# A change to a kernel

A Trainium2 kernel in raw Bass. Each change is traced through the code before it is run; then its result is given, and at the end why.

## The inputs

From the reference program:

~~~python
kernel_name = 'mk_adj_resnorm_d2_adj_r2_d921f2'
~~~

The reference program's inputs, by name, type and shape:

~~~text
x: float32 [16, 512, 128]
adj: float32 [512, 512]
L0_gnn_Wg0: float32 [128, 128]
L0_gnn_bg0: float32 [128]
L0_gnn_Wg1: float32 [128, 128]
L0_gnn_bg1: float32 [128]
L0_gnn_Wih: float32 [4, 512, 128]
L0_gnn_Whh: float32 [4, 512, 128]
L0_gnn_bih: float32 [4, 512]
L0_gnn_bhh: float32 [4, 512]
L1_gnn_W_lin: float32 [128, 128]
L1_gnn_W_val: float32 [128, 128]
L1_gnn_a: float32 [4, 32]
L1_gnn_W_out: float32 [128, 128]
L1_gnn_src: int32 [256]
L1_gnn_dst: int32 [256]
~~~

## The kernel

This version passes the check below. Parts that the changes do not touch are left out, as marked.

~~~python
import concourse.bass as bass
from concourse import mybir
from contextlib import ExitStack
B, T, D = 16, 512, 128
G = 4
ITERS = B // G
NC = T // 128
HEADS, E = 4, 256
EC = E // 128
SKIPS = 4
R, Q = 12, 43
RFULL = T - R * (Q - 1)
CUT = RFULL * Q
W = 2 * G * Q
W4 = 3 * (G // 2) * Q
EPS = 1e-5
LOG_EPS = 1e-8
SLOPE = 0.2
FAR = 3e38
GI, GF, GG, GO = range(4)
C_ID, C_MASK, C_NODE, C_NROW, C_IOTA, C_EDGE, C_ONES, C_EALL, C_END = (
    0, 128, 192, 196, 708, 964, 966, 1094, 1606)
def lstm_jobs():
    jobs = [(1, 0, s, s % 3) for s in range(6)]
# ... lines 25 to 27 left out
LSTM = lstm_jobs()
NL = len(LSTM)
def width(job):
    return W4 if job[0] == 4 else W
def gates_of(job):
    return [GI, GG, GO] if job[1] == 0 else [GI, GG, GF, GO]
def done_before(n):
    p, t, k, _ = LSTM[n]
    if p == 1:
        return 0
    last = {2: (1, 0, 2 * k + 1), 3: (2, 1, k + 1), 4: (3, 2, 1)}[p]
    return 1 + next(m for m, j in enumerate(LSTM) if j[:3] == last)
def last_user(n):
    return next((m for m in range(n - 1, -1, -1) if LSTM[m][3] == LSTM[n][3]), None)
# ... lines 42 to 78 stand in the diff
                     f"Y{_k}": ("z2_ready", 4, 2 * _k + 2), f"H{_k}": ("h2_ready", 8, 4 * _k + 4),
# ... lines 80 to 85 stand in the diff
    f32, f32r, i32 = mybir.dt.float32, mybir.dt.float32r, mybir.dt.int32
    ALU, ACT, AX = mybir.AluOpType, mybir.ActivationFunctionType, mybir.AxisListType
    HI, LO = 0, 1
    ctx = ExitStack()
    with ctx:
        def sb(name, shape, dt=f32):
            return ctx.enter_context(nc.sbuf_tensor(name, shape, dt))
        def sem(name):
            return ctx.enter_context(nc.semaphore(name))
        adj_s = sb("adj_s", [128, 2, NC, T], f32r)
        wg_s = sb("wg_s", [128, 2, 2, D], f32r)
        wa_s = sb("wa_s", [128, 2, 3, D], f32r)
        wl_s = sb("wl_s", [128, 2, 2, SKIPS, 4 * D], f32r)
        sel_g = sb("sel_g", [128, NC, 2 * E], f32r)
        sel_s = sb("sel_s", [128, EC, T], f32r)
        br_t = sb("br_t", [128, T])
        b1_t = sb("b1_t", [128, D])
        lbias = sb("lbias", [128, 2, SKIPS, 4])
        ident = sb("ident", [128, 128])
        eall = sb("eall", [16, G, 128])
        a_blk = sb("a_blk", [128, G, 16])
        log_b = sb("log_b", [16, E])
        seg = sb("seg", [16, 4, E])
        half_c = sb("half_c", [128, 1])
        eps8 = sb("eps8", [128, 1])
        x_in = sb("x_in", [128, 2, NC, D])
        buf_a = sb("buf_a", [128, 2, G, T], f32r)
        buf_b = sb("buf_b", [128, 2, G, T], f32r)
        h_t = sb("h_t", [128, 2, R, G, Q], f32r)
        gates = sb("gates", [128, 3, 4, W])
        cell = sb("cell", [128, 3, W])
        rec = sb("rec", [128, 3, 2, W], f32r)
        hn = sb("hn", [128, G, T])
        res = sb("res", [128, G, NC, D])
        buf_c = sb("buf_c", [128, 2, G, T], f32r)
        buf_d = sb("buf_d", [128, 2, G, T], f32r)
        stats = sb("stats", [128, G * NC, 6])
        mv = sb("mv", [128, G * NC, 2])
# ... lines 124 to 131 stand in the diff
                 "q_full q_scaled v_full v_copied lrelu_ready sc_full shifted exp_done attn_ready ab_full "
                 "m_ready m_hi m_split mw_full mw_hi mw_ready out_full out_ready "
                 "n_summed out_summed ones_r dve_chain").split()
        S = {n: sem(n) for n in names}
        block = ctx.enter_context(nc.Block())
        def need(eng, name, value):
            if not isinstance(value, int) or value > 0:
                eng.wait_ge(S[name], value)
        def in_order(eng, handle):
            for job, g in BEFORE + body(0):
                handle(job, g, g)
            with eng.Fori(1, ITERS - 1) as i:
                for job, off in BODY:
                    handle(job, i + off, 1 + off)
# ... lines 146 to 152 stand in the diff
        def toks(hl, job, step=None):
            p, t, k, _ = job
            t = t if step is None else step
            if p == 1:
# ... lines 157 to 162 left out
            return h_t[:, hl, t:t + 9:4, h * k:h * k + h, :].rearrange("p r b q -> p r (b q)")
        def cols(ap, job):
            n = 3 if job[0] == 4 else 2
            return ap[:, 0:width(job)].rearrange("p (r c) -> p r c", r=n)
# ... lines 167 to 204 stand in the diff
                        sp.wait_ge(S["out_ready"], 2 * (it - 1) + k + 1)
                        sp.dma_start(out[it - 1, :, pair], res[:, pair, :, :]).then_inc(S[f"st_out{k}"], 16)
                        sp.wait_ge(S[f"st_out{k}"], 16 * it)
                    sp.dma_start(res[:, pair, :, :], x[it, :, pair]).then_inc(S[f"ld_res{k}"], 16)
            for k in range(2):
                pair = slice(2 * k, 2 * k + 2)
                sp.wait_ge(S["out_ready"], 2 * (ITERS - 1) + k + 1)
                sp.dma_start(out[ITERS - 1, :, pair], res[:, pair, :, :]).then_inc(S[f"st_out{k}"], 16)
            for k in range(2):
# ... lines 214 to 224 stand in the diff
                        pool.wait_ge(S["x_hi"], 4 * i + b + 1)
                        pool.tensor_tensor(buf_a[:, LO, b, :], flat(x_in[:, b % 2]), buf_a[:, HI, b, :].bitcast(f32),
                                           ALU.subtract).then_inc(S["x_ready"], 1)
                elif job == "K":
                    pool.wait_ge(S["h_ready"], NL * i + NL)
                    need(pool, "m_split", 2 * i)
                    for b in range(G):
                        for r0, r1, c, q in pieces(b):
# ... lines 233 to 238 stand in the diff
                    r = rstd[:, 8 * k:8 * k + 8]
                    pool.tensor_tensor(r, r, half_c[:, 0:1].broadcast_to([128, 8]), ALU.pow)\
                        .then_inc(S["rstd_ready"], 1)
                elif job in ("A0", "A1"):
                    for b in PAIR[job]:
                        pool.wait_ge(S["x1_hi"], 4 * i + b + 1)
                        pool.tensor_tensor(buf_c[:, LO, b, :], flat(res[:, b]), buf_c[:, HI, b, :].bitcast(f32),
                                           ALU.subtract).then_inc(S["x1_ready"], 1)
                elif job in ("AB0", "AB1"):
                    k = int(job[2])
                    pool.wait_ge(S["m_hi"], 2 * i + k + 1)
                    pool.tensor_tensor(buf_c[:, LO, k, :], hn[:, 2 + k, :], buf_c[:, HI, k, :].bitcast(f32),
                                       ALU.subtract).then_inc(S["m_split"], 1)
# ... lines 252 to 284 stand in the diff
                        act.activation(buf_a[:, HI, b, :], flat(x_in[:, b % 2]), ACT.Copy).then_inc(S["x_hi"], 1)
                elif kind == "U":
                    for b in PAIR[job]:
                        act.wait_ge(S["u_full"], 4 * i + b + 1)
                        act.activation(buf_b[:, HI, b, :], bank(job, like, b % 2), ACT.Copy).then_inc(S["u_hi"], 1)
                elif kind == "Z":
                    for b in PAIR[job]:
                        act.wait_ge(S["z_sum"], 4 * i + b + 1)
                        act.activation(buf_a[:, HI, b, :], bank(job, like, b % 2), ACT.Relu).then_inc(S["z_hi"], 1)
                elif kind == "Y":
                    for b in PAIR[job]:
# ... lines 296 to 303 stand in the diff
                                           bank(job, like, b % 2)[:, c].rearrange("p (r q) -> p r q", q=q),
                                           ACT.Relu).then_inc(S["h2_hi"], 1)
                elif isinstance(job, int):
                    p, _, _, s = LSTM[job]
                    w = width(LSTM[job])
                    before = last_user(job)
                    for n, g in enumerate(gates_of(LSTM[job])):
# ... lines 311 to 317 stand in the diff
                    act.activation(gates[:, s, GG, 0:w], cell[:, s, 0:w], ACT.Tanh).then_inc(S["tanh_done"], 1)
                elif kind == "A":
                    for b in PAIR[job]:
                        act.wait_ge(S["x1_norm"], 4 * i + b + 1)
                        need(act, "out_full", 4 * i)
                        act.activation(buf_c[:, HI, b, :], flat(res[:, b]), ACT.Copy).then_inc(S["x1_hi"], 1)
                elif kind == "GX":
                    for b in PAIR[job]:
                        act.wait_ge(S["gx_full"], 4 * i + b + 1)
                        act.activation(buf_d[:, HI, b, :], bank(job, like, b % 2), ACT.Copy).then_inc(S["gx_hi"], 1)
                elif kind == "Q":
                    for k in range(2):
                        act.wait_ge(S["q_full"], 2 * i + k + 1)
                        act.activation(hn[:, k, :], bank(job, like, k), ACT.Copy, scale=SLOPE).then_inc(S["q_scaled"], 1)
                elif kind == "V":
                    for k in range(2):
                        act.wait_ge(S["v_full"], 2 * i + k + 1)
                        act.activation(hn[:, 2 + k, :], bank(job, like, k), ACT.Copy).then_inc(S["v_copied"], 1)
                elif kind == "SC":
                    act.wait_ge(S["shifted"], i + 1)
                    act.activation(sm[:, 2, :], sm[:, 0, :], ACT.Exp).then_inc(S["exp_done"], 1)
                elif kind == "AB":
                    k = int(job[2])
                    act.wait_ge(S["m_ready"], 2 * i + k + 1)
                    act.activation(buf_c[:, HI, k, :], hn[:, 2 + k, :], ACT.Copy).then_inc(S["m_hi"], 1)
                elif kind == "MW":
                    for k in range(EC):
                        act.wait_ge(S["mw_full"], 2 * i + k + 1)
                        act.activation(buf_c[:, HI, 2 + k, :], bank(job, like, k), ACT.Copy).then_inc(S["mw_hi"], 1)
# ... lines 347 to 427 stand in the diff
                           ALU.subtract).then_inc(S["u_ready"], 1)
                elif kind == "Z":
                    for b in PAIR[job]:
                        dve.wait_ge(S["z_full"], 4 * i + b + 1)
                        v = bank(job, like, b % 2)
                        TT(v, v, br_t[:, :], ALU.add).then_inc(S["z_sum"], 1)
                    for b in PAIR[job]:
                        dve.wait_ge(S["z_hi"], 4 * i + b + 1)
                        dve.scalar_tensor_tensor(buf_a[:, LO, b, :], bank(job, like, b % 2), 0.0,
                                                 buf_a[:, HI, b, :].bitcast(f32),
                                                 ALU.max, ALU.subtract).then_inc(S["h1_ready"], 1)
                elif kind == "Y":
                    for b in PAIR[job]:
                        dve.wait_ge(S["z2_full"], 4 * i + b + 1)
                        v = bank(job, like, b % 2).rearrange("p (c h) -> p c h", h=D)
                        TT(v, v, b1_t[:, :].unsqueeze(1).broadcast_to([128, NC, D]), ALU.add).then_inc(S["z2_sum"], 1)
                    for b in PAIR[job]:
                        dve.wait_ge(S["z2_hi"], 4 * i + b + 1)
                        TT(buf_b[:, LO, b, :], bank(job, like, b % 2), buf_b[:, HI, b, :].bitcast(f32),
                           ALU.subtract).then_inc(S["z2_ready"], 1)
# ... lines 448 to 477 left out
                elif kind == "N":
                    k = int(job[1])
                    dve.wait_ge(S[f"ld_res{k}"], 16 * i + 16)
                    for b in PAIR[job]:
                        dve.wait_ge(S["n_full"], 4 * i + b + 1)
                        ins = TT(flat(res[:, b]), flat(res[:, b]), bank(job, like, b % 2), ALU.add)
                    ins.then_inc(S["n_summed"], 1)
                elif kind in ("S", "T"):
# ... lines 486 to 490 left out
                    for m in range(8 * k, 8 * k + 8):
                        ins = dve.bn_stats(stats[:, m, :], res[:, m // NC, m % NC, :])
                    link(ins)
                    dve.tensor_copy(small[:, 20 + k:21 + k], stats[:, 0, 0:1])
                    for m in range(8 * k, 8 * k + 8):
                        ins = dve.bn_aggr(mv[:, m, :], stats[:, m, :])
                    link(ins)
                    TS(rstd[:, 8 * k:8 * k + 8], mv[:, 8 * k:8 * k + 8, 1], EPS, None, ALU.add).then_inc(S["var_ready"], 1)
                elif kind in ("A", "F"):
                    k = int(job[1])
                    dve.wait_ge(S["rstd_ready"], 4 * i + 2 * (kind == "F") + k + 1)
                    for m in range(8 * k, 8 * k + 8):
                        v = res[:, m // NC, m % NC, :]
                        ins = TS(v, v, mv[:, m, 0:1], rstd[:, m:m + 1], ALU.subtract, ALU.mult)
# ... lines 505 to 517 left out
                elif kind == "SC":
# ... lines 519 to 523 left out
                    TT(s0, s0, s2, ALU.subtract).then_inc(S["shifted"], 1)
# ... lines 525 to 528 left out
                    TT(s0, s0, s2, ALU.mult).then_inc(S["attn_ready"], 1)
                elif kind == "AB":
# ... lines 531 to 533 left out
                    TT(hn[:, 2 + k, :], hn[:, 2 + k, :], bank(job, like, 0), ALU.mult).then_inc(S["m_ready"], 1)
                elif kind == "MW":
                    for k in range(EC):
                        dve.wait_ge(S["mw_hi"], 2 * i + k + 1)
                        TT(buf_c[:, LO, 2 + k, :], bank(job, like, k), buf_c[:, HI, 2 + k, :].bitcast(f32),
                           ALU.subtract).then_inc(S["mw_ready"], 1)
                elif kind == "O":
                    for n, c in enumerate(PAIR[job]):
                        dve.wait_ge(S["out_full"], 4 * i + c + 1)
# ... lines 543 to 551 stand in the diff
                for job, off in BODY:
                    handle(job, i + off, 1 + off)
                assert count[0] == DVE_LINKS, count[0]
# ... lines 555 to 558 left out
        def _(pe):
            mm = pe.matmul
            def exact3(o, l, r, start, stop):
# ... lines 562 to 616 stand in the diff
                               [buf_b[:, hl, b, :] for hl in (HI, LO)], True, True).then_inc(S["z_full"], 1)
                elif kind == "Y":
                    for b in PAIR[job]:
                        pe.wait_ge(S["h1_ready"], 4 * i + b + 1)
                        for c in range(NC):
                            m = exact3(bank(job, like, b % 2)[:, c * 128:(c + 1) * 128],
                                       [buf_a[:, hl, b, c * 128:(c + 1) * 128] for hl in (HI, LO)],
                                       [wg_s[:, hl, 1, :] for hl in (HI, LO)], True, True)
                        m.then_inc(S["z2_full"], 1)
# ... lines 626 to 638 stand in the diff
                            m.then_inc(S["gate_full"], 1)
                    if t:
                        pe.wait_ge(S["h_ready"], NL * i + last_user(job) + 1)
# ... lines 642 to 644 left out
                elif kind == "N":
                    pe.wait_ge(S["hn_ready"], 8 * i + 4 * int(job[1]) + 4)
# ... lines 647 to 696 left out
def kernel(x, adj, L0_gnn_Wg0, L0_gnn_bg0, L0_gnn_Wg1, L0_gnn_bg1, L0_gnn_Wih, L0_gnn_Whh, L0_gnn_bih,
# ... lines 698 to 703 left out
    consts = np.zeros((128, C_END), np.float32)
# ... lines 705 to 712 left out
    consts[:, C_EDGE:C_EDGE + EC] = np.arange(E).reshape(EC, 128).T
    consts[:, C_ONES:C_ONES + 128] = 1.0
    X = np.asarray(x)[:, order, :].reshape(ITERS, G, NC, 128, D).transpose(0, 3, 1, 2, 4)
# ... lines 716 to 722 stand in the diff
    arrays = {
        "x": X, "adjT": A, "consts": consts, "edge_col": cols, "edge_row": rows,
        "w_gnn": stack([L0_gnn_Wg0, L0_gnn_Wg1, np.asarray(L1_gnn_W_lin).T, np.asarray(L1_gnn_W_val).T,
# ... lines 726 to 740 left out
~~~

## The check

Each version is built for the chip and then run in the instruction-level simulator with its race detector on. The run must end, and the outputs must be finite and agree with the reference within bounds. A version can fail by a data race, a semaphore race, a deadlock, NaN or inf, wrong values, a read of memory that it has not written, or a refusal by the build. The simulator fills memory that was never written with NaN and refuses most reads of bytes that still belong to an earlier tile.

## Change 1, to the kernel above

~~~diff
--- before.py
+++ after.py
@@ -42,37 +42,55 @@
 GATES = sum(len(gates_of(j)) for j in LSTM)
 def gates_before(n):
     return sum(len(gates_of(j)) for j in LSTM[:n])
-GNN_FIRST = ["X0", "X1", "U0", "U1", "Z0", "Z1", "Y0", "Y1", "H0", "H1"]
-ATTENTION = ["S0", "A0", "S1", "A1", "GX0", "GX1", "Q", "V", "SC", "AB0", "AB1", "MW", "O0", "O1",
-             "T0", "F0", "T1", "F1"]
+FIRST_TEXT = "X0 X1 U0 U1 W Z0 Z1 Y0 Y1 X0+ X1+ LW H0 H1"
 BODY_TEXT = """
-    0 X0+ 1 S0- 2 U0+ 3 A0- X1+ 4 S1- 5 U1+
-    6 A1- GX0- 7 Z0+ 8 GX1- 9 Z1+ 10 Q- 11 V-
-    12 Y0+ 13 SC- 14 Y1+ 15 AB0- 16 AB1- 17 MW-
+    0 1 S0- 2 U0+ 3 S1- A0- 4 U1+ 5 A1-
+    6 GX0- 7 Z0+ 8 GX1- 9 Z1+ 10 Q- 11 V-
+    12 Y0+ 13 SC- 14 Y1+ X0++ 15 AB0- X1++ 16 AB1- 17 MW-
     18 O0- 19 O1- 20 T0- 21 F0- T1- 22 F1- 23 24 25
     H0+ K H1+ N0 N1
 """
+LAST_TEXT = "S0- S1- A0- A1- GX0- GX1- Q- V- SC- AB0- AB1- MW- O0- O1- T0- T1- F0- F1-"
+ONCE = {1: "P", 3: "E", 6: "L", 8: "LN"}
 def parse(text):
     jobs = []
     for word in text.split():
-        offset = {"+": 1, "-": -1}.get(word[-1], 0)
         name = word.rstrip("+-")
-        jobs.append((int(name) if name.isdigit() else name, offset))
+        jobs.append((int(name) if name.isdigit() else name, word.count("+") - word.count("-")))
     return jobs
 BODY = parse(BODY_TEXT)
-assert sorted(map(str, [j for j, _ in BODY])) == sorted(map(str, GNN_FIRST + ATTENTION + ["K", "N0", "N1"] + list(range(NL))))
 def body(i):
-    return [(job, i + off) for job, off in BODY if 0 <= i + off < ITERS]
-BEFORE = [(job, 0) for job in GNN_FIRST]
-AFTER = [(job, ITERS - 1) for job in ATTENTION]
-NO_PSUM = {"X0", "X1", "K", "S0", "S1", "A0", "A1", "T0", "T1", "F0", "F1"}
-ORDER = [j for j in BEFORE + [j for i in range(ITERS) for j in body(i)] + AFTER if j[0] not in NO_PSUM]
-HALF = {j: n % 2 for n, j in enumerate(ORDER)}
-HELD_BY = {j: ORDER[n - 2] if n >= 2 else None for n, j in enumerate(ORDER)}
+    out = []
+    for job, off in BODY:
+        if 0 <= i + off < ITERS:
+            out.append((job, i + off))
+        if i == 0 and off == 0 and job in ONCE:
+            out.append((ONCE[job], 0))
+    return out
+BEFORE = parse(FIRST_TEXT)
+AFTER = [(job, ITERS + off) for job, off in parse(LAST_TEXT)]
+EVERY = BEFORE + [j for i in range(ITERS) for j in body(i)] + AFTER
+assert len(set(EVERY)) == len(EVERY) == ITERS * (len(BODY)) + len(ONCE) + 2
+TAKES = {"W": 2, "P": 1, "E": 2, "L": 2, "LN": 1, "Q": 2, "V": 2, "SC": 1, "AB0": 1, "AB1": 1, "MW": 2}
+TAKES.update({f"{name}{k}": 2 for name in "U Z Y H N GX O".split() for k in range(2)})
+TAKES.update({n: len(gates_of(LSTM[n])) for n in range(NL)})
+def ring():
+    banks, held, at, holder = {}, {}, 0, [None] * 8
+    for job in EVERY:
+        if job[0] not in TAKES:
+            continue
+        banks[job] = [(at + n) % 8 for n in range(TAKES[job[0]])]
+        at = (at + TAKES[job[0]]) % 8
+        held[job] = list(dict.fromkeys(holder[n] for n in banks[job] if holder[n]))
+        for n in banks[job]:
+            holder[n] = job
+    return banks, held
+BANKS, HELD_BY = ring()
 for _job, _off in BODY:
-    if _job not in NO_PSUM:
-        (_a, _b), _c = ((_job, 1 + _off), (_job, 2 + _off)), None
-        assert HALF[_a] == HALF[_b] and HELD_BY[_b] == (HELD_BY[_a][0], HELD_BY[_a][1] + 1)
+    if _job in TAKES:
+        _a, _b = (_job, 1 + _off), (_job, 2 + _off)
+        if _b in BANKS:
+            assert BANKS[_a] == BANKS[_b] and HELD_BY[_b] == [(j, g + 1) for j, g in HELD_BY[_a]]
 READ_OUT = {"SC": ("shifted", 1, 1), "Q": ("lrelu_ready", 2, 2), "V": ("v_copied", 2, 2), "MW": ("mw_ready", 2, 2)}
 for _k in range(2):
     READ_OUT.update({f"U{_k}": ("u_ready", 4, 2 * _k + 2), f"Z{_k}": ("h1_ready", 4, 2 * _k + 2),
@@ -80,6 +98,8 @@
                      f"N{_k}": ("n_summed", 2, _k + 1), f"GX{_k}": ("gx_ready", 4, 2 * _k + 2),
                      f"AB{_k}": ("m_ready", 2, _k + 1), f"O{_k}": ("out_summed", 2, _k + 1)})
 READ_OUT.update({n: ("gate_act", GATES, gates_before(n + 1)) for n in range(NL)})
+READ_OUT.update({"W": ("bias_terms", 0, 1), "P": ("ranked", 0, 1), "E": ("selections", 0, 1), "L": ("edge_adj", 0, 1),
+                 "LN": ("log_done", 0, 1)})
 DVE_LINKS = 79
 def build(nc, x, adjT, consts, edge_col, edge_row, w_gnn, b_gnn0, b_gnn1, w_ih, w_hh, b_ih, b_hh,
           a_col, out):
@@ -124,8 +144,9 @@
         rstd = sb("rstd", [128, G * NC])
         sm = sb("sm", [16, 3, E])
         ps = ctx.enter_context(nc.psum_tensor("ps", [128, 8, 512], f32))
-        names = ("ld_x0 ld_x1 ld_res0 ld_res1 ld_adj ld_const ld_edge ld_w ld_lw ld_b st_out0 st_out1 "
-                 "setup_dve setup_pe setup_act setup_pool start "
+        names = ("ld_x0 ld_x1 ld_res0 ld_res1 ld_adj ld_const ld_edge ld_ident ld_w ld_lw ld_b st_out0 st_out1 "
+                 "cleared adj_hi adj_split w_hi w_split lw_hi lw_split0 lw_split1 row_sums bias_terms keyed "
+                 "keys_spread ranked sorted selections dst_rows edge_adj edge_rows log_done "
                  "x_hi x_ready u_full u_hi u_ready z_full z_sum z_hi h1_ready z2_full z2_sum z2_hi z2_ready "
                  "h2_full h2_hi h2_ready gate_full gate_act cell_ready tanh_done h_ready "
                  "hn_ready n_full var_ready rstd_ready x1_norm x1_hi x1_ready gx_full gx_hi gx_ready "
@@ -146,7 +167,9 @@
             for job, g in body(ITERS - 1) + AFTER:
                 handle(job, g, g)
         def bank(job, like, n):
-            return ps[:, 4 * HALF[job, like] + n, :]
+            return ps[:, BANKS[job, like][n], :]
+        def gate_bank(job, like, g):
+            return bank(job, like, gates_of(LSTM[job]).index(g))
         def flat(ap):
             return ap.rearrange("p c d -> p (c d)")
         PAIR = {f"{name}{k}": (2 * k, 2 * k + 1) for name in "X U Z Y H N S A GX T F O".split() for k in range(2)}
@@ -167,38 +190,42 @@
         def pieces(b):
             for r0, r1, c0, c1, q in ((0, RFULL, 0, CUT, Q), (RFULL, R, CUT, T, Q - 1)):
                 yield r0, r1, slice(c0, c1), q
-        sc = hn[:, :, :].rearrange("p b t -> p (b t)")
-        w_raw = sc[:, 0:5 * D]
-        cst = gates[:, :, :, :].rearrange("p a b c -> p (a b c)")
+        w_raw = hn[:, :, :].rearrange("p b t -> p (b t)")[:, 0:5 * D]
+        edgerow_i = hn[:, :, :].rearrange("p b t -> p (b t)")[0:1, 1024:1024 + E].bitcast(i32)
+        edge_i = hn[:, :, :].rearrange("p b t -> p (b t)")[:, 1536:1540].bitcast(i32)
         raw_adj = res[:, :, :, :].rearrange("p c t d -> p c (t d)")
-        tmp = sc[:, 1024:2048]
-        lw_raw = cst[:, 0:4096].rearrange("p (a s n) -> p a s n", a=2, s=SKIPS)
-        const_t = cell[:, :, :].rearrange("p s c -> p (s c)")[:, 0:C_EALL - C_NODE]
+        lw_raw = gates[:, :, :, :].rearrange("p a b c -> p (a b c)")[:, 0:4096]\
+            .rearrange("p (a s n) -> p a s n", a=2, s=SKIPS)
+        once = res[:, :, :, :].rearrange("p b c d -> p (b c d)")
+        const_t, tmp = once[:, 0:C_EALL - C_NODE], once[:, 1024:2048]
+        perm = tmp[:, 512:1024].rearrange("p (c r) -> p c r", c=EC)
+        spread = tmp[:, 0:512].rearrange("p (k n) -> p k n", k=4)
+        spread_adj = perm
         def C(a, b):
             return const_t[:, a - C_NODE:b - C_NODE]
-        edge_i = sb("edge_i", [128, 4], i32)
-        edgerow_i = x_in[0:1, 0, :, :].rearrange("p c d -> p (c d)").bitcast(i32)
+        ones1 = cell[0:1, 0, 0:128]
         edge_f = sb("edge_f", [128, 4])
         small = sb("small", [128, 24])
         ones_r = rec[:, 0, HI, 0:128]
         @block.sync
         def _(sp):
-            sp.dma_start(raw_adj, adjT).then_inc(S["ld_adj"], 16)
-            sp.dma_start(w_raw, w_gnn).then_inc(S["ld_w"], 16)
-            sp.dma_start(lw_raw[:, 0, :, :], w_ih).then_inc(S["ld_lw"], 16)
-            sp.dma_start(lw_raw[:, 1, :, :], w_hh).then_inc(S["ld_lw"], 16)
+            for c in range(NC):
+                sp.dma_start(raw_adj[:, c, :], adjT[:, c]).then_inc(S["ld_adj"], 16)
             def load_x(it):
                 for b in range(G):
                     if G * it + b >= 2:
                         sp.wait_ge(S["x_ready"], G * it + b - 1)
-                    elif b == 0:
-                        sp.wait_ge(S["setup_dve"], 1)
                     sp.dma_start(x_in[:, b % 2, :, :], x[it, :, b]).then_inc(S[f"ld_x{b % 2}"], 16)
             load_x(0)
-            sp.wait_ge(S["start"], 1)
+            sp.dma_start(lw_raw[:, 0, :, :], w_ih).then_inc(S["ld_lw"], 16)
+            sp.dma_start(lw_raw[:, 1, :, :], w_hh).then_inc(S["ld_lw"], 16)
+            sp.wait_ge(S["adj_split"], NC)
+            sp.dma_start(const_t, consts[:, C_NODE:C_EALL]).then_inc(S["ld_const"], 16)
+            load_x(1)
+            sp.wait_ge(S["log_done"], 1)
             for it in range(ITERS):
-                if it + 1 < ITERS:
-                    load_x(it + 1)
+                if it + 2 < ITERS:
+                    load_x(it + 2)
                 for k in range(2):
                     pair = slice(2 * k, 2 * k + 2)
                     if it:
@@ -214,11 +241,12 @@
                 sp.wait_ge(S[f"st_out{k}"], 16 * ITERS)
         @block.gpsimd
         def _(pool):
-            pool.memset(half_c[:, :], -0.5).then_inc(S["setup_pool"], 1)
-            pool.memset(eps8[:, :], LOG_EPS).then_inc(S["setup_pool"], 1)
             pool.memset(ones_r.bitcast(f32), 1.0).then_inc(S["ones_r"], 1)
-            pool.memset(seg[:, :, :], 0.0).then_inc(S["setup_pool"], 1)
-            pool.memset(h_t[:, :, :, :, :].bitcast(f32), 0.0).then_inc(S["setup_pool"], 1)
+            pool.memset(ones1, 1.0).then_inc(S["ones_r"], 1)
+            pool.memset(h_t[:, :, :, :, :].bitcast(f32), 0.0).then_inc(S["cleared"], 1)
+            pool.memset(half_c[:, :], -0.5).then_inc(S["cleared"], 1)
+            pool.memset(eps8[:, :], LOG_EPS).then_inc(S["cleared"], 1)
+            pool.memset(seg[:, :, :], 0.0).then_inc(S["cleared"], 1)
             def handle(job, i, like):
                 if job in ("X0", "X1"):
                     for b in PAIR[job]:
@@ -233,6 +261,10 @@
                             hi, lo = (h_t[:, hl, r0:r1, b, 0:q].bitcast(f32) for hl in (HI, LO))
                             pool.tensor_tensor(hn[:, b, c].rearrange("p (r q) -> p r q", q=q), hi, lo, ALU.add)\
                                 .then_inc(S["hn_ready"], 1)
+                elif job == "LW":
+                    pool.wait_ge(S["lw_hi"], 2)
+                    pool.tensor_tensor(wl_s[:, LO, 1, :, :], lw_raw[:, 1, :, :], wl_s[:, HI, 1, :, :].bitcast(f32),
+                                       ALU.subtract).then_inc(S["lw_split1"], 1)
                 elif job in ("S0", "S1", "T0", "T1"):
                     k = int(job[1])
                     pool.wait_ge(S["var_ready"], 4 * i + 2 * (job[0] == "T") + k + 1)
@@ -252,33 +284,37 @@
             in_order(pool, handle)
         @block.scalar
         def _(act):
-            act.dma_start(const_t, consts[:, C_NODE:C_EALL]).then_inc(S["ld_const"], 16)
-            act.dma_start(ident[:, :], consts[:, C_ID:C_ID + 128]).then_inc(S["ld_const"], 16)
-            act.dma_start(a_blk[:, :, :].rearrange("p b h -> p (b h)"),
-                          consts[:, C_MASK:C_MASK + 64]).then_inc(S["ld_const"], 16)
-            act.dma_start(eall[:, :, :].rearrange("p b h -> p (b h)"),
-                          consts[0:16, C_EALL:C_EALL + 512]).then_inc(S["ld_const"], 16)
-            act.dma_start(edge_i[:, :], edge_col).then_inc(S["ld_edge"], 16)
-            act.dma_start(edgerow_i[:, 0:2 * E], edge_row).then_inc(S["ld_edge"], 16)
+            act.dma_start(w_raw, w_gnn).then_inc(S["ld_w"], 16)
+            act.dma_start(b1_t[0:1, :], b_gnn1).then_inc(S["ld_b"], 16)
             act.dma_start(small[:, 0:1], b_gnn0).then_inc(S["ld_b"], 16)
             act.dma_start(small[:, 1:2], a_col).then_inc(S["ld_b"], 16)
             act.dma_start(lbias[:, 0, :, :], b_ih).then_inc(S["ld_b"], 16)
             act.dma_start(lbias[:, 1, :, :], b_hh).then_inc(S["ld_b"], 16)
-            act.dma_start(b1_t[0:1, :], b_gnn1).then_inc(S["ld_b"], 16)
-            act.wait_ge(S["ld_adj"], 16)
-            act.activation(adj_s[:, HI, :, :], raw_adj, ACT.Copy).then_inc(S["setup_act"], 1)
-            act.wait_ge(S["ld_w"], 16)
-            act.activation(wg_s[:, HI, :, :].rearrange("p a n -> p (a n)"), w_raw[:, 0:2 * D], ACT.Copy).then_inc(S["setup_act"], 1)
-            act.activation(wa_s[:, HI, :, :].rearrange("p a n -> p (a n)"), w_raw[:, 2 * D:5 * D], ACT.Copy).then_inc(S["setup_act"], 1)
-            act.wait_ge(S["ld_lw"], 32)
-            for m in range(2):
-                act.activation(wl_s[:, HI, m, :, :], lw_raw[:, m, :, :], ACT.Copy).then_inc(S["setup_act"], 1)
-            act.wait_ge(S["setup_pool"], 2)
-            act.wait_ge(S["setup_pe"], 6)
-            act.activation(log_b[:, :], ps[0:16, 6, 0:E], ACT.Ln, bias=eps8[0:16, :]).then_inc(S["setup_act"], 1)
+            act.dma_start(ident[:, :], consts[:, C_ID:C_ID + 128]).then_inc(S["ld_ident"], 16)
+            act.dma_start(a_blk[:, :, :].rearrange("p b h -> p (b h)"),
+                          consts[:, C_MASK:C_MASK + 64]).then_inc(S["ld_b"], 16)
+            act.dma_start(eall[:, :, :].rearrange("p b h -> p (b h)"),
+                          consts[0:16, C_EALL:C_EALL + 512]).then_inc(S["ld_ident"], 16)
+            act.dma_start(edge_i, edge_col).then_inc(S["ld_edge"], 16)
+            act.dma_start(edgerow_i, edge_row).then_inc(S["ld_edge"], 16)
+            act.wait_ge(S["ld_adj"], 16 * NC)
+            for c in range(NC):
+                act.activation(adj_s[:, HI, c, :], raw_adj[:, c, :], ACT.Copy).then_inc(S["adj_hi"], 1)
             def handle(job, i, like):
                 kind = job if isinstance(job, int) else job.rstrip("01")
-                if kind == "X":
+                if kind == "W":
+                    act.wait_ge(S["ld_w"], 16)
+                    act.activation(flat(wg_s[:, HI]), w_raw[:, 0:2 * D], ACT.Copy).then_inc(S["w_hi"], 1)
+                    act.activation(flat(wa_s[:, HI]), w_raw[:, 2 * D:5 * D], ACT.Copy).then_inc(S["w_hi"], 1)
+                elif kind == "LW":
+                    act.wait_ge(S["ld_lw"], 32)
+                    for m in range(2):
+                        act.activation(wl_s[:, HI, m, :, :], lw_raw[:, m, :, :], ACT.Copy).then_inc(S["lw_hi"], 1)
+                elif kind == "LN":
+                    act.wait_ge(S["edge_rows"], 1)
+                    act.activation(log_b[:, :], bank(job, like, 0)[0:16, 0:E], ACT.Ln, bias=eps8[0:16, :])\
+                        .then_inc(S["log_done"], 1)
+                elif kind == "X":
                     for b in PAIR[job]:
                         act.wait_ge(S[f"ld_x{b % 2}"], 32 * i + 16 * (b // 2) + 16)
                         need(act, "z2_full", 4 * i)
@@ -296,8 +332,8 @@
                         act.wait_ge(S["z2_sum"], 4 * i + b + 1)
                         act.activation(buf_b[:, HI, b, :], bank(job, like, b % 2), ACT.Copy).then_inc(S["z2_hi"], 1)
                 elif kind == "H":
-                    need(act, "hn_ready", 8 * i)
-                    for b in PAIR[job]:
+                    for b in PAIR[job]:
+                        need(act, "hn_ready", 8 * i + 2 * b - 6)
                         act.wait_ge(S["h2_full"], 4 * i + b + 1)
                         for r0, r1, c, q in pieces(b):
                             act.activation(h_t[:, HI, r0:r1, b, 0:q],
@@ -311,7 +347,7 @@
                         act.wait_ge(S["gate_full"], GATES * i + gates_before(job) + n + 1)
                         if n == 0 and before is not None:
                             act.wait_ge(S["h_ready"], NL * i + before + 1)
-                        act.activation(gates[:, s, g, 0:w], bank(job, like, g)[:, 0:w],
+                        act.activation(gates[:, s, g, 0:w], gate_bank(job, like, g)[:, 0:w],
                                        ACT.Tanh if g == GG else ACT.Sigmoid,
                                        bias=lbias[:, 0, p - 1, g:g + 1]).then_inc(S["gate_act"], 1)
                     act.wait_ge(S["cell_ready"], NL * i + job + 1)
@@ -347,81 +383,90 @@
             in_order(act, handle)
         @block.vector
         def _(dve):
-            chain = [0]
-            def link(ins):
-                chain[0] += 1
-                ins.then_inc(S["dve_chain"], 1)
-                dve.wait_ge(S["dve_chain"], chain[0])
             TT, TS = dve.tensor_tensor, dve.tensor_scalar
-            dve.wait_ge(S["ld_edge"], 32)
-            dve.wait_ge(S["ld_const"], 64)
-            dve.wait_ge(S["ld_b"], 80)
-            row = tmp[0:1, 0:2 * E]
-            link(dve.tensor_copy(edge_f[:, :], edge_i[:, :]))
-            link(dve.tensor_copy(row, edgerow_i[:, 0:2 * E]))
-            key = small[:, 2:4]
-            for c in range(EC):
-                link(TS(key[:, c:c + 1], edge_f[:, c:c + 1], float(E), None, ALU.mult))
-                link(TT(key[:, c:c + 1], key[:, c:c + 1], C(C_EDGE + c, C_EDGE + c + 1), ALU.add))
-            link(TS(row[:, 0:E], row[:, 0:E], float(E), None, ALU.mult))
-            TT(row[:, 0:E], row[:, 0:E], C(C_IOTA, C_IOTA + E)[0:1, :], ALU.add).then_inc(S["setup_dve"], 1)
-            link(TT(lbias[:, 0, :, :], lbias[:, 0, :, :], lbias[:, 1, :, :], ALU.add))
-            link(TS(a_blk[:, :, :], a_blk[:, :, :], small[:, 1:2], None, ALU.mult))
-            dve.wait_ge(S["setup_pe"], 1)
-            perm = tmp[:, 512:1024].rearrange("p (c r) -> p c r", c=EC)
-            rank = small[:, 4:6]
-            for c in range(EC):
-                link(TS(tmp[:, 0:E], ps[:, 0, 0:E], key[:, c:c + 1], None, ALU.is_lt))
-                link(dve.reduce_sum(rank[:, c:c + 1], tmp[:, 0:E], AX.X))
-                link(TS(perm[:, c, :], C(C_IOTA, C_IOTA + E), rank[:, c:c + 1], None, ALU.is_equal))
-            spread = tmp[:, 0:512].rearrange("p (k n) -> p k n", k=4)
-            for k in range(4):
-                link(TS(spread[:, k, :], C(C_ONES, C_ONES + 128), edge_f[:, k:k + 1], None, ALU.mult))
-            dve.tensor_copy(b1_t[:, :], ps[:, 1, 0:D]).then_inc(S["setup_dve"], 1)
-            dve.wait_ge(S["setup_pe"], 2)
-            dve.wait_ge(S["setup_act"], 3)
-            TT(adj_s[:, LO, :, :], raw_adj, adj_s[:, HI, :, :].bitcast(f32), ALU.subtract).then_inc(S["setup_dve"], 1)
-            link(TT(flat(wg_s[:, LO]), w_raw[:, 0:2 * D], flat(wg_s[:, HI]).bitcast(f32), ALU.subtract))
-            link(TT(flat(wa_s[:, LO]), w_raw[:, 2 * D:5 * D], flat(wa_s[:, HI]).bitcast(f32), ALU.subtract))
-            for c in range(NC):
-                node = C(C_NODE + c, C_NODE + c + 1)
-                link(TS(sel_g[:, c, E:2 * E], ps[:, 2, E:2 * E], node, None, ALU.is_equal))
-                link(dve.scalar_tensor_tensor(sel_g[:, c, 0:E], ps[:, 2, 0:E], node,
-                                              sel_g[:, c, E:2 * E].bitcast(f32), ALU.is_equal, ALU.add))
-            link(dve.tensor_copy(small[:, 6:8], ps[:, 3, 0:EC]))
-            for c in range(EC):
-                link(TS(sel_s[:, c, :], C(C_NROW, C_NROW + T), small[:, 6 + c:7 + c], None, ALU.is_equal))
-            link(dve.tensor_copy(sm[:, 0, :], ps[0:16, 2, 0:E]))
-            dve.wait_ge(S["setup_pool"], 4)
-            link(TT(seg[:, 0, 1:E], sm[:, 0, 1:E], sm[:, 0, 0:E - 1], ALU.is_equal))
-            link(TT(seg[:, 1, 0:E - 1], sm[:, 0, 1:E], sm[:, 0, 0:E - 1], ALU.is_equal))
-            for k in range(2):
-                link(TS(seg[:, 2 + k, :], seg[:, k, :], FAR, -FAR, ALU.mult, ALU.add))
-            dve.wait_ge(S["setup_pe"], 3)
-            link(TS(br_t[:, :], ps[:, 7, :], small[:, 0:1], None, ALU.mult))
-            dve.tensor_copy(small[:, 8:10], small[:, 6:8]).then_inc(S["setup_dve"], 1)
-            for c in range(EC):
-                dve.wait_ge(S["setup_pe"], 4 + c)
-                link(TT(tmp[:, 0:T], ps[:, 4 + c, :], sel_s[:, c, :].bitcast(f32), ALU.mult))
-                link(dve.reduce_sum(small[:, 10 + c:11 + c], tmp[:, 0:T], AX.X))
-                link(TS(tmp[:, 512 + 16 * c:528 + 16 * c], C(C_ONES, C_ONES + 16), small[:, 10 + c:11 + c], None, ALU.mult))
-            dve.tensor_copy(small[:, 12:14], small[:, 6:8]).then_inc(S["setup_dve"], 1)
-            dve.wait_ge(S["setup_act"], 5)
-            for m in range(2):
-                link(TT(wl_s[:, LO, m, :, :], lw_raw[:, m, :, :], wl_s[:, HI, m, :, :].bitcast(f32), ALU.subtract))
-            dve.wait_ge(S["setup_act"], 6)
-            for n, name in enumerate(("start",)):
-                dve.tensor_copy(small[:, 16 + n:17 + n], small[:, 6:7]).then_inc(S[name], 1)
-            setup_links = chain[0]
             count = [0]
-            where = [setup_links]
+            where = [0]
             def link(ins):
                 count[0] += 1
                 ins.then_inc(S["dve_chain"], 1)
                 dve.wait_ge(S["dve_chain"], where[0] + count[0])
+            for c in range(NC):
+                dve.wait_ge(S["adj_hi"], c + 1)
+                TT(adj_s[:, LO, c, :], raw_adj[:, c, :], adj_s[:, HI, c, :].bitcast(f32), ALU.subtract)\
+                    .then_inc(S["adj_split"], 1)
+            def bias_terms(job):
+                dve.wait_ge(S["w_hi"], 2)
+                TT(flat(wg_s[:, LO]), w_raw[:, 0:2 * D], flat(wg_s[:, HI]).bitcast(f32), ALU.subtract).then_inc(S["w_split"], 1)
+                TT(flat(wa_s[:, LO]), w_raw[:, 2 * D:5 * D], flat(wa_s[:, HI]).bitcast(f32), ALU.subtract)
+                dve.wait_ge(S["ld_b"], 96)
+                link(TT(lbias[:, 0, :, :], lbias[:, 0, :, :], lbias[:, 1, :, :], ALU.add))
+                link(TS(a_blk[:, :, :], a_blk[:, :, :], small[:, 1:2], None, ALU.mult))
+                dve.wait_ge(S["row_sums"], 1)
+                TS(br_t[:, :], bank(job, 0, 0), small[:, 0:1], None, ALU.mult)
+                link(dve.tensor_copy(b1_t[:, :], bank(job, 0, 1)[:, 0:D]))
+                dve.tensor_copy(small[:, 16:17], small[:, 1:2]).then_inc(S["bias_terms"], 1)
+            row = tmp[0:1, 0:E]
+            key = small[:, 2:4]
+            def edge_keys():
+                dve.wait_ge(S["ld_edge"], 32)
+                dve.wait_ge(S["ld_const"], 16)
+                dve.tensor_copy(edge_f[:, :], edge_i)
+                link(dve.tensor_copy(row, edgerow_i))
+                for c in range(EC):
+                    link(TS(key[:, c:c + 1], edge_f[:, c:c + 1], float(E), None, ALU.mult))
+                    link(TT(key[:, c:c + 1], key[:, c:c + 1], C(C_EDGE + c, C_EDGE + c + 1), ALU.add))
+                link(TS(row, row, float(E), None, ALU.mult))
+                TT(row, row, C(C_IOTA, C_IOTA + E)[0:1, :], ALU.add).then_inc(S["keyed"], 1)
+            def edge_ranks(job):
+                dve.wait_ge(S["keys_spread"], 1)
+                rank = small[:, 4:6]
+                for c in range(EC):
+                    link(TS(tmp[:, 0:E], bank(job, 0, 0)[:, 0:E], key[:, c:c + 1], None, ALU.is_lt))
+                    link(dve.reduce_sum(rank[:, c:c + 1], tmp[:, 0:E], AX.X))
+                    link(TS(perm[:, c, :], C(C_IOTA, C_IOTA + E), rank[:, c:c + 1], None, ALU.is_equal))
+                for k in range(4):
+                    link(TS(spread[:, k, :], C(C_ONES, C_ONES + 128), edge_f[:, k:k + 1], None, ALU.mult))
+                dve.tensor_copy(small[:, 17:18], small[:, 1:2]).then_inc(S["ranked"], 1)
+            def edge_selections(job):
+                dve.wait_ge(S["sorted"], 1)
+                both = bank(job, 0, 0)
+                for c in range(NC):
+                    node = C(C_NODE + c, C_NODE + c + 1)
+                    link(TS(sel_g[:, c, E:2 * E], both[:, E:2 * E], node, None, ALU.is_equal))
+                    dve.scalar_tensor_tensor(sel_g[:, c, 0:E], both[:, 0:E], node,
+                                             sel_g[:, c, E:2 * E].bitcast(f32), ALU.is_equal, ALU.add)
+                link(dve.tensor_copy(small[:, 6:8], bank(job, 0, 1)[:, 0:EC]))
+                for c in range(EC):
+                    TS(sel_s[:, c, :], C(C_NROW, C_NROW + T), small[:, 6 + c:7 + c], None, ALU.is_equal)
+                link(dve.tensor_copy(sm[:, 0, :], both[0:16, 0:E]))
+                dve.wait_ge(S["cleared"], 4)
+                link(TT(seg[:, 0, 1:E], sm[:, 0, 1:E], sm[:, 0, 0:E - 1], ALU.is_equal))
+                link(TT(seg[:, 1, 0:E - 1], sm[:, 0, 1:E], sm[:, 0, 0:E - 1], ALU.is_equal))
+                for k in range(2):
+                    link(TS(seg[:, 2 + k, :], seg[:, k, :], FAR, -FAR, ALU.mult, ALU.add))
+                dve.tensor_copy(small[:, 18:19], small[:, 1:2]).then_inc(S["selections"], 1)
+            def edge_adj(job):
+                for c in range(EC):
+                    dve.wait_ge(S["dst_rows"], 1 + c)
+                    link(TT(tmp[:, 0:T], bank(job, 0, c), sel_s[:, c, :].bitcast(f32), ALU.mult))
+                    link(dve.reduce_sum(small[:, 10 + c:11 + c], tmp[:, 0:T], AX.X))
+                    link(TS(spread_adj[:, c, 0:16], C(C_ONES, C_ONES + 16), small[:, 10 + c:11 + c], None, ALU.mult))
+                dve.tensor_copy(small[:, 19:20], small[:, 1:2]).then_inc(S["edge_adj"], 1)
             def handle(job, i, like):
                 kind = job if isinstance(job, int) else job.rstrip("01")
-                if kind == "U":
+                if kind == "W":
+                    bias_terms(job)
+                elif kind == "LW":
+                    dve.wait_ge(S["lw_hi"], 1)
+                    TT(wl_s[:, LO, 0, :, :], lw_raw[:, 0, :, :], wl_s[:, HI, 0, :, :].bitcast(f32),
+                       ALU.subtract).then_inc(S["lw_split0"], 1)
+                elif kind == "P":
+                    edge_ranks(job)
+                elif kind == "E":
+                    edge_selections(job)
+                elif kind == "L":
+                    edge_adj(job)
+                elif kind == "U":
                     for b in PAIR[job]:
                         dve.wait_ge(S["u_hi"], 4 * i + b + 1)
                         TT(buf_b[:, LO, b, :], bank(job, like, b % 2), buf_b[:, HI, b, :].bitcast(f32),
@@ -543,9 +588,12 @@
                         ins = TT(res[:, :, c, :], res[:, :, c, :],
                                  bank(job, like, n).rearrange("p (b d) -> p b d", b=G), ALU.add)
                     ins.then_inc(S["out_summed"], 1)
-            for job, g in BEFORE + body(0):
+            for job, g in BEFORE:
                 handle(job, g, g)
-            before_loop = setup_links + count[0]
+            edge_keys()
+            for job, g in body(0):
+                handle(job, g, g)
+            before_loop = count[0]
             with dve.Fori(1, ITERS - 1) as i:
                 count[0] = 0
                 where[0] = DVE_LINKS * i + (before_loop - DVE_LINKS)
@@ -562,55 +610,59 @@
                 mm(o, l[HI], r[HI], start=start, stop=False)
                 mm(o, l[HI], r[LO], start=False, stop=False)
                 return mm(o, l[LO], r[HI], start=False, stop=stop)
-            ones = C(C_ONES, C_ONES + 128)
-            pe.wait_ge(S["setup_dve"], 1)
-            mm(ps[:, 0, 0:E], ones[0:1, :], tmp[0:1, 0:E], start=True, stop=True)
-            mm(ps[:, 1, 0:D], ones[0:1, :], b1_t[0:1, :], start=True, stop=True).then_inc(S["setup_pe"], 1)
-            pe.wait_ge(S["setup_dve"], 2)
-            perm = tmp[:, 512:1024].rearrange("p (c r) -> p c r", c=EC)
-            spread = tmp[:, 0:512].rearrange("p (k n) -> p k n", k=4)
-            for k in range(2):
-                for c in range(EC):
-                    mm(ps[:, 2, k * E:(k + 1) * E], spread[:, 2 * k + c, :], perm[:, c, :], start=(c == 0), stop=(c == EC - 1))
-            for rc in range(EC):
-                for c in range(EC):
-                    m = mm(ps[:, 3, rc:rc + 1], perm[:, c, rc * 128:(rc + 1) * 128], edge_f[:, c:c + 1], start=(c == 0), stop=(c == EC - 1))
-            m.then_inc(S["setup_pe"], 1)
-            pe.wait_ge(S["setup_dve"], 3)
-            pe.wait_ge(S["ones_r"], 1)
-            for c in range(NC):
-                for hl in (HI, LO):
-                    m = mm(ps[:, 7, :], ones_r, adj_s[:, hl, c, :], start=(c == 0 and hl == HI), stop=(c == NC - 1 and hl == LO))
-            m.then_inc(S["setup_pe"], 1)
-            pe.wait_ge(S["setup_dve"], 4)
-            for ec in range(EC):
-                for c in range(NC):
-                    for hl in (HI, LO):
-                        m = mm(ps[:, 4 + ec, :], sel_g[:, c, E + ec * 128:E + (ec + 1) * 128], adj_s[:, hl, c, :],
-                               start=(c == 0 and hl == HI), stop=(c == NC - 1 and hl == LO))
-                m.then_inc(S["setup_pe"], 1)
-            pe.wait_ge(S["setup_dve"], 5)
-            for ec in range(EC):
-                m = mm(ps[0:16, 6, ec * 128:(ec + 1) * 128], tmp[:, 512 + 16 * ec:528 + 16 * ec], ident[:, :], start=True, stop=True)
-            m.then_inc(S["setup_pe"], 1)
-            pe.wait_ge(S["start"], 1)
             def handle(job, i, like):
                 kind = job if isinstance(job, int) else job.rstrip("01")
-                if job in NO_PSUM:
+                if job not in TAKES:
                     return
-                holder = HELD_BY[job, like]
-                if holder is not None:
-                    name, per, n = READ_OUT[holder[0]]
-                    pe.wait_ge(S[name], per * (i + holder[1] - like) + n)
-                if kind in ("U", "H"):
+                for before, g in HELD_BY[job, like]:
+                    name, per, n = READ_OUT[before]
+                    pe.wait_ge(S[name], per * (i + g - like) + n if per else n)
+                if kind == "W":
+                    pe.wait_ge(S["ones_r"], 2)
+                    for c in range(NC):
+                        for hl in (HI, LO):
+                            mm(bank(job, like, 0), ones_r, adj_s[:, hl, c, :], start=(c == 0 and hl == HI), stop=(c == NC - 1 and hl == LO))
+                    pe.wait_ge(S["ld_b"], 96)
+                    mm(bank(job, like, 1)[:, 0:D], ones1, b1_t[0:1, :], start=True, stop=True).then_inc(S["row_sums"], 1)
+                elif kind == "P":
+                    pe.wait_ge(S["keyed"], 1)
+                    mm(bank(job, like, 0)[:, 0:E], C(C_ONES, C_ONES + 128)[0:1, :], tmp[0:1, 0:E], start=True, stop=True).then_inc(S["keys_spread"], 1)
+                elif kind == "E":
+                    pe.wait_ge(S["ranked"], 1)
+                    for k in range(2):
+                        for c in range(EC):
+                            mm(bank(job, like, 0)[:, k * E:(k + 1) * E], spread[:, 2 * k + c, :], perm[:, c, :], start=(c == 0), stop=(c == EC - 1))
+                    for rc in range(EC):
+                        for c in range(EC):
+                            m = mm(bank(job, like, 1)[:, rc:rc + 1], perm[:, c, rc * 128:(rc + 1) * 128], edge_f[:, c:c + 1], start=(c == 0), stop=(c == EC - 1))
+                    m.then_inc(S["sorted"], 1)
+                elif kind == "L":
+                    pe.wait_ge(S["selections"], 1)
+                    for ec in range(EC):
+                        for c in range(NC):
+                            for hl in (HI, LO):
+                                m = mm(bank(job, like, ec), sel_g[:, c, E + ec * 128:E + (ec + 1) * 128], adj_s[:, hl, c, :],
+                                       start=(c == 0 and hl == HI), stop=(c == NC - 1 and hl == LO))
+                        m.then_inc(S["dst_rows"], 1)
+                elif kind == "LN":
+                    pe.wait_ge(S["ld_ident"], 32)
+                    pe.wait_ge(S["edge_adj"], 1)
+                    for ec in range(EC):
+                        m = mm(bank(job, like, 0)[0:16, ec * 128:(ec + 1) * 128], spread_adj[:, ec, 0:16], ident[:, :], start=True, stop=True)
+                    m.then_inc(S["edge_rows"], 1)
+                elif kind in ("U", "H"):
                     src, ready, full = (buf_a, "x_ready", "u_full") if kind == "U" else (buf_b, "z2_ready", "h2_full")
                     for b in PAIR[job]:
                         pe.wait_ge(S[ready], 4 * i + b + 1)
                         for c in range(NC):
+                            if (job, like, b) == ("U0", 0, 0):
+                                pe.wait_ge(S["adj_split"], c + 1)
                             m = exact3(bank(job, like, b % 2), [src[:, hl, b, c * 128:(c + 1) * 128] for hl in (HI, LO)],
                                        [adj_s[:, hl, c, :] for hl in (HI, LO)], c == 0, c == NC - 1)
                         m.then_inc(S[full], 1)
                 elif kind == "Z":
+                    if like == 0:
+                        pe.wait_ge(S["w_split"], 1)
                     for b in PAIR[job]:
                         pe.wait_ge(S["u_ready"], 4 * i + b + 1)
                         exact3(bank(job, like, b % 2), [wg_s[:, hl, 0, :] for hl in (HI, LO)],
@@ -626,13 +678,16 @@
                 elif isinstance(job, int):
                     p, t, k, s = LSTM[job]
                     if job == 0:
+                        if like == 0:
+                            pe.wait_ge(S["lw_split0"], 1)
+                            pe.wait_ge(S["lw_split1"], 1)
                         pe.wait_ge(S["h2_ready"], 8 * i + 8)
                     if p > 1 and t == 0:
                         pe.wait_ge(S["h_ready"], NL * i + done_before(job))
                     wi, wh = ([[wl_s[:, hl, m, p - 1, g * D:(g + 1) * D] for hl in (HI, LO)] for g in range(4)]
                               for m in range(2))
                     todo = gates_of(LSTM[job])
-                    o = {g: cols(bank(job, like, g), LSTM[job]) for g in todo}
+                    o = {g: cols(gate_bank(job, like, g), LSTM[job]) for g in todo}
                     for g in todo:
                         m = exact3(o[g], wi[g], [toks(hl, LSTM[job]) for hl in (HI, LO)], True, t == 0)
                         if t == 0:
@@ -716,7 +771,7 @@
     A = np.asarray(adj)[order][:, order].T.reshape(NC, 128, T).transpose(1, 0, 2)
     src, dst = np.asarray(L1_gnn_src), np.asarray(L1_gnn_dst)
     cols = np.concatenate([src.reshape(EC, 128), dst.reshape(EC, 128)]).T
-    rows = np.concatenate([src, dst])[None, :]
+    rows = src[None, :]
     stack = lambda ws: np.concatenate([np.asarray(w) for w in ws], axis=1)
     gate_cols = lambda w: np.asarray(w).transpose(2, 0, 1)
     bias = lambda v: np.asarray(v).reshape(SKIPS, 4, D).transpose(2, 0, 1)
~~~

### Trace

1. The diff in order, without judgement.
   - Schedule: `FIRST_TEXT`, `BODY_TEXT`, `LAST_TEXT` and `ONCE` replace the job lists. `parse` counts every `+` and `-`. `X0++` and `X1++` get offset 2.
   - PSUM: the two halves become a ring of eight banks (`TAKES`, `BANKS`, `HELD_BY` as a list). `READ_OUT` gains W, P, E, L, LN.
   - Semaphores: the `setup_*` and `start` names are replaced by `adj_hi`, `adj_split`, `keyed`, `ranked`, `log_done` and others.
   - Aliases: `const_t`, `tmp`, `perm` and `spread` move into `res`; the edge integers move into `hn`; `ones1` sits in `cell`.
   - Sync queue: adjacency load split by chunk; `load_x(0)`, `load_x(1)` early; the rest as `load_x(it + 2)`.
   - Pool: memset order, `LW` split of half the LSTM weights.
   - ACT: setup becomes W, LW, LN; H waits per batch on `hn_ready`.
   - DVE and PE: setup code becomes jobs; `edge_keys()` runs between `BEFORE` and `body(0)`.
   - Host: `rows = src[None, :]`.

2. Do the build-time assertions hold? Body jobs outside the LSTM: U, Z, Y, H, N, GX, O are fourteen jobs of 2 banks, 28; Q 2, V 2, SC 1, AB0 1, AB1 1, MW 2 give 9; sum 37. The LSTM has numbers 0 to 25, so 26 jobs. The visible `done_before` table points to 6 + 6 + 6 + 8 jobs, with gates 18 + 21 + 22 + 30 = 91. 37 + 91 = 128, a multiple of 8, so banks repeat per trip, as far as the printed lines show. For `EVERY`, X0 appears as 0 and 1 in `BEFORE`, 2 in `body(0)`, 3 in `body(1)`; `body(2)` would give 4, which `0 <= i + off < ITERS` drops. That is four entries. The other jobs have four as well, plus four `ONCE` jobs and W, LW: the count matches. The assertions pass.

3. Does the overlay of `res` race? `raw_adj` covers 2048 columns; `const_t` takes 0 to 901, `tmp` 1024 to 2047. The constants load follows `sp.wait_ge(S["adj_split"], NC)`, and DVE increments that after reading each chunk and after waiting for `adj_hi`. DVE writes `tmp` only after `ld_const`. The residual load comes after `log_done`, behind `edge_rows` and `edge_adj`. Closed.

4. Do the moved edge integers collide in `hn`? `w_raw` is columns 0 to 639, the row integers 1024 to 1279, the column integers 1536 to 1539. Pool writes `hn` in K only after `h_ready` at `NL * i + NL`, long after `edge_keys()`. `ld_edge` is two DMAs, waited at 32. `ld_b` is six DMAs, waited at 96. Both are full counts, which is what the Trainium skill (DMA page) requires before data may be taken as landed.

5. Is the cleared `h_t` ordered before the H writes, now that `start` is gone? Pool issues its memset of `h_t` before any X job, and its `x_ready` increments come later on the same queue. H follows `x_ready` through U, Z and Y. The Trainium skill gives the Pool queue as strict FIFO per core and an instruction's completion as joining all eight cores, so a later completed instruction has every core past the memset. `need(act, "hn_ready", 8 * i + 2 * b - 6)` equals 8(i-1) + 2b + 2, the two pieces of batch b in the previous K. Closed.

6. Is `lw_raw` in `gates` overwritten early? ACT writes `gates` for LSTM job 0 after `gate_full`, and PE issues job 0 only after `lw_split0` and `lw_split1`. Closed. `ones1` in `cell` is read by W, which PE finishes before any gate. Closed.

7. Does `X0++` keep its buffer order in the prologue? In `body(0)` it is job (X0, 2), and ACT needs `z2_full` at 8. `Y0+` and `Y1+` produce counts 5 to 8 earlier in the order. The input wait for batch 0 is 32·2 + 16 = 80 on `ld_x0`; `load_x(2)` is issued after `log_done`, and LN precedes `X0++`. It proceeds.

8. What does the device loop do with offset 2? The unchanged lines are:
   `with eng.Fori(1, ITERS - 1) as i:`
   `for job, off in BODY:`
   `handle(job, i + off, 1 + off)`.
   `ITERS = B // G` is 16 // 4 = 4. The tail handles `body(ITERS - 1)`, that is trip 3, so the loop must run trips 1 and 2 only. Nothing in these lines applies the bound that `body` applies. The previous largest offset was 1, so trip 2 reached iteration 3. Now trip 1 gives (X0, 3), and trip 2 gives (X0, 4), an iteration that does not exist.

9. Does any wait stop iteration 4? ACT for X executes `act.wait_ge(S[f"ld_x{b % 2}"], 32 * i + 16 * (b // 2) + 16)`. With i = 4, b = 0 the value is 128 + 0 + 16 = 144 on `ld_x0`. Sync issues `load_x(0)`, `load_x(1)` and `load_x(it + 2)` only while `it + 2 < ITERS`, so iterations 2 and 3. Each iteration has batches 0 and 2 on `ld_x0`: 2·16 = 32. Four iterations give 128. No other printed line increments `ld_x0`. 128 never reaches 144.

10. Could ACT pass that wait in another way? The wait is emitted unconditionally inside `for b in PAIR[job]`, and `handle` has no guard before it. ACT is one in-order stream, so after `X0++` in trip 2 the jobs `AB0-`, `X1++`, `AB1-`, `MW-` and LSTM jobs 15 onward never issue. Pool meets the same iteration: `x_hi` at 4·4 + 0 + 1 = 17, with at most 16 produced. DVE then starves on `mw_hi`, PE on `READ_OUT` counts, and Sync waits for `out_ready` and never stores iteration 1. The run cannot end.

11. Is anything met earlier? The prologue and trip 1 show no unordered pair: bank reuse is guarded for every holder in the list, and DVE's link count is unchanged because X adds nothing on that engine. The assertion over `EVERY` does not see the loop's extra job because it uses `body`.

12. Forecast: the build assertions should pass, prologue and trip 1 proceed, and trip 2 stalls with ACT waiting for 144 on a semaphore that ends at 128. This holds on every schedule. The result is a hang.

Verdict before the run: it deadlocks (chance of passing: 4 in 100).

### Result

The version deadlocked.

~~~text
DeadlockException: Deadlock detected!
simulate(): machine quiescent with 31 timeline(s) still parked — deadlock:
  core 0 I-102: parked on SemWait { wait: SyncWait { sync_type: semaphore, id: 180, ant_name: Some("out_ready"), wait_mode: sem_ge_imm, wait_value: Some(3), wait_reg: None }, receive_overhead_ns: 0 }
  core 0 I-1057: parked on SemWait { wait: SyncWait { sync_type: semaphore, id: 100, ant_name: Some("ld_x0"), wait_mode: sem_ge_reg, wait_value: None, wait_reg: Some("Activation_tmp_1053") }, receive_overhead_ns: 4 }
  core 0 I-202: parked on SemWait { wait: SyncWait { sync_type: semaphore, id: 132, ant_name: Some("x_hi"), wait_mode: sem_ge_reg, wait_value: None, wait_reg: Some("Pool_tmp_199") }, receive_overhead_ns: 35 }
  core 0 I-2606: parked on SemWait { wait: SyncWait { sync_type: semaphore, id: 149, ant_name: Some("gate_act"), wait_mode: sem_ge_reg, wait_value: None, wait_reg: Some("DVE_tmp_2603") }, receive_overhead_ns: 7 }
  core 0 I-5066: parked on SemWait { wait: SyncWait { sync_type: semaphore, id: 149, ant_name: Some("gate_act"), wait_mode: sem_ge_reg, wait_value: None, wait_reg: Some("PE_tmp_5063") }, receive_overhead_ns: 29 }
[cut]
~~~

## Trying a fix

Steps 8 to 10 found this: `X0++` in trip 2 is iteration 4. I-1057 is ACT's `ld_x0` wait, for 144 against 128; I-202 is Pool's `x_hi`, I-102 Sync's `out_ready` 3. Trip 2 must go through `body`, which applies the bound and keeps the two-ahead prefetch.

~~~diff
--- before.py
+++ after.py
@@ -162,8 +162,8 @@
             for job, g in BEFORE + body(0):
                 handle(job, g, g)
-            with eng.Fori(1, ITERS - 1) as i:
+            with eng.Fori(1, ITERS - 2) as i:
                 for job, off in BODY:
                     handle(job, i + off, 1 + off)
-            for job, g in body(ITERS - 1) + AFTER:
+            for job, g in body(ITERS - 2) + body(ITERS - 1) + AFTER:
                 handle(job, g, g)
         def bank(job, like, n):
~~~

The loop keeps trip 1, whose `X0++` is iteration 3; `body(2)` drops iteration 4 and emits every other job once, with constant counts and banks from `ring()`. DVE may keep two trips, since X has no branch there and its link base is untouched. New risks are a loop of one trip and any left-out line tied to the old bounds. Trip 3 and `LAST_TEXT` have not been reached yet and could hide a second fault, but their counts appear sound. Chance of passing: 83 in 100.

The patched version passed the check.

The run confirms that dropping iteration 4 clears the stall, and that the one-trip loop, trip 3 and `LAST_TEXT` hold; the patched version was not run on a chip. It cures the fault and keeps `X0++` and `X1++`. It gives up one device-loop trip, now written out in the engines that use `in_order`. The two changed lines ran only together. That DVE has no `X` branch rests partly on left-out lines of its `handle`; the pass agrees with it. `BODY_TEXT` is another place, but offset 1 there is not enough alone: (`X0`, 1) and (`X1`, 1) already stand in `FIRST_TEXT`, and the assertion over `EVERY` refuses a job listed twice. It would also give up the deeper prefetch.

## Why change 1 failed

The rule comes from the code's arithmetic: a loop over trips with an offset added to the index reaches the last trip plus the largest offset, and the bound inside `body` covers only jobs written out at build time. Before the change the largest offset was 1, which protected these lines. A chip would hang as well: the Trainium skill (debugging hangs) lists unsatisfiable semaphore waits as a cause.

The trace in hindsight. Steps 8 and 9 decided it, and they hold. One false step, 10: "DVE then starves on `mw_hi`"; the message parks DVE on `gate_act`, which fits job 15 coming straight after `X0++`. Step 10's predictions for Pool and Sync match the message. Step 2's split into 6 + 6 + 6 + 8 jobs and 91 gates rests on the left-out body of `lstm_jobs`; the run building and reaching this wait agrees with the assertions holding. Step 11's claim of nothing earlier is supported by the report naming only the deadlock, and by the pass of the patched version, which leaves the prologue and trip 1 as they were.

To carry over. When a software-pipelined job moves to a larger iteration offset, check the last device-loop trip plus that offset against the iteration count, since a bound in the build-time schedule need not exist in the loop.
